# Quantized context product, residual layer norm, and a four-bit gated feed-forward

A Trainium2 kernel in raw Bass, and a series of changes to it. Each change is traced through the code, then its result is given.

The kernel normalizes and quantizes eight 128-row tiles of `x2`, multiplies them with the quantized context `ctxq`, and adds the scaled product with row and column corrections back into `x2`. A second normalization is transposed into `xT` as high and low fp16 parts, and the feed-forward takes four-bit weights that DVE unpacks, scales and transposes, with ACT and DVE or Pool forming the high and low parts. TensorE works in the eight banks of `ps`: `product` uses banks 0 to 5, the up projections banks 0 to 3, and transposes and down projections banks 4 to 7. The two batches are written out straight-line, and most of the remaining weight pieces run in `Fori(1, PAIRS)` loops on SP, ACT, DVE and PE. Every cross-engine order, and many on one engine, comes from explicit semaphore counts such as `aT_psum`, `aT_ok`, `s1_done` and `xT_lo`.

## The inputs

The reference program's inputs, by name, type and shape:

~~~text
x: float32 [2, 512, 1024]
ctx_4096: float32 [2, 1024, 1024]
L0_xattn_x1_scale: float32 [1]
L0_xattn_x1_zp: float32 [1]
L0_xattn_x2_scale: float32 [1]
L0_xattn_x2_zp: float32 [1]
L0_ffn_w1: int32 [22016, 64]
L0_ffn_s1: float32 [44032]
L0_ffn_w2: int32 [22016, 64]
L0_ffn_s2: float32 [44032]
L0_ffn_w3: int32 [22016, 64]
L0_ffn_s3: float32 [44032]
~~~

## The kernel

This version passes the check below.

~~~python
from contextlib import ExitStack
import concourse.bass as bass
from concourse import mybir
P = 128
Q = 32
NQ = P // Q
D = 1024
ROWS = 1024
NB = 2
TT = ROWS // P
TPB = TT // NB
HALF = 512
GROUP = 64
HID = 2752
NG = HID // GROUP
SLOTS = 11
PER_Q = 10
PAIRS = 5
KC = D // P
HB = HID // Q
UB = (D // 2) // Q
EPS = 1e-5
CENTER = 128.0
ROUND = float(2 ** 23)
X_SCALE = float(2 ** 10)
W_SCALE = float(2 ** 10)
H_SHIFT = 13
ALU = mybir.AluOpType
ACT = mybir.ActivationFunctionType
F32 = mybir.dt.float32
F16 = mybir.dt.float16
BF16 = mybir.dt.bfloat16
I32 = mybir.dt.int32
AX = mybir.AxisListType
RABS = bass.bass_isa.ReduceOp.absmax
def build(nc, x, ctx_in, s_x1, z_x1, s_x2, z_x2, w1, s1, w2, s2, w3, s3, out):
    x_rows = x.rearrange("b (t p) d -> p (b t) d", p=P)
    out_rows = out.rearrange("b (t p) d -> p (b t) d", p=P)
    ctx_rows = ctx_in.rearrange("b (k p) n -> p (b k) n", p=P)
    w13_rows = [w.rearrange("(h j) c -> h (j c)", j=8) for w in (w1, w3)]
    s13_rows = [s.rearrange("(b q g) -> q b g", q=Q, g=16) for s in (s1, s3)]
    w2_pairs = w2.rearrange("(b q i) c -> q b i c", q=Q, i=NG)
    s2_pairs = s2.rearrange("(b q g) -> q b g", q=Q, g=2 * NG)
    with ExitStack() as es:
        def sb(name, shape, dt):
            return es.enter_context(nc.sbuf_tensor(name, shape, dt))
        def sem(name):
            return es.enter_context(nc.semaphore(name))
        x2 = sb("x2", [P, TT, D], F32)
        xT = sb("xT", [P, 2, KC, ROWS], F16)
        w13T = sb("w13T", [P, 2, 2, 2, KC, 256], F16)
        w2T = sb("w2T", [P, 2, 2, 2, 2, HALF], F16)
        ctxq = w2T[:, :, :, :, :, :].rearrange("p a b c d n -> p (a b c d n)").bitcast(BF16) \
            .rearrange("p (k n) -> p k n", k=KC)
        hT = sb("hT", [P, 2, 2, 2, ROWS], F16)
        raw13 = sb("raw13", [P, 2, 2, NQ, 2, GROUP], I32)
        land = sb("land", [P, 4, D], F32)
        land_more = w13T[:, 1, :, :, :, :].rearrange("p m h k n -> p (m h k n)").bitcast(F32) \
            .rearrange("p (r n) -> p r n", r=4)
        ctx_at = [land[:, r, :] for r in range(4)] + [land_more[:, r, :] for r in range(4)]
        raw2 = land[:, 0:3, :].bitcast(I32)
        raw2e = raw2[:, 0, :].rearrange("p (b c) -> p b c", c=GROUP)
        raw2o = raw2[:, 1:3, :].rearrange("p t n -> p (t n)").rearrange("p (b i c) -> p b i c", i=2, c=GROUP)
        w4 = sb("w4", [P, 2, D], I32)
        wt = sb("wt", [P, 2, D], F32)
        hbuf = sb("hbuf", [P, 2, HALF], F32)
        vbuf = sb("vbuf", [P, 2, D], F32)
        aq = [hT[:, i // 2, 1, i % 2, :].bitcast(BF16) for i in range(TPB)]
        aT = sb("aT", [P, KC, HALF], BF16)
        ccol = sb("ccol", [P, 2, HALF], F32)
        s13n = hT[:, 0, 0, :, :].rearrange("p e n -> p (e n)").bitcast(F32)[:, 0:2 * HB * 4] \
            .rearrange("p (m b g) -> p m b g", m=2, g=4)
        s13 = sb("s13", [P, 2, SLOTS, 2, NQ, 4], F32)
        s2t = sb("s2t", [P, UB, 53], F32)
        s2l = sb("s2l", [P, UB, 44], F32)
        ident = sb("ident", [P, P], F32)
        identb = sb("identb", [P, P], BF16)
        ones = sb("ones", [P, P], BF16)
        cst = sb("cst", [P, 16], F32)
        stats = sb("stats", [P, TPB, 2, 6], F32)
        mv = sb("mv", [P, TPB, 2], F32)
        rst = sb("rst", [P, TPB], F32)
        lnA = sb("lnA", [P, NB, TPB], F32)
        lnB = sb("lnB", [P, NB, TPB], F32)
        ln2A = sb("ln2A", [P, NB, TPB], F32)
        rsum = sb("rsum", [P, NB, TPB], F32)
        rterm = sb("rterm", [P, NB, TPB], F32)
        smax = sb("smax", [P, 4], F32)
        gmax = sb("gmax", [P, 4], F32)
        sinv = sb("sinv", [P, 4], F32)
        sc = sb("sc", [P, 8], F32)
        ps = es.enter_context(nc.psum_tensor("ps", [P, 8, HALF], F32))
        S1, Z1, S2, Z2, R1, R2, D1, D2, S12, CS, CB, RS, TMP = range(13)
        def c(i):
            return cst[:, i:i + 1]
        CW1, CW3, CW2, SA, SH, SO = range(6)
        def k(i):
            return sc[:, i:i + 1]
        cst_in = sem("cst_in")
        x_in = [sem(f"x_in{t}") for t in range(TT)]
        ctx_in_s = [sem(f"ctx_in{r}") for r in range(8)]
        s13_in = sem("s13_in")
        s2_in = sem("s2_in")
        raw13_in = [sem("raw1_in"), sem("raw3_in")]
        raw2_in = sem("raw2_in")
        zeroed = sem("zeroed")
        consts = sem("consts")
        s13_sorted = sem("s13_sorted")
        vchain = sem("vchain")
        cst_ok = sem("cst_ok")
        smax_ok = sem("smax_ok")
        gmax_ok = sem("gmax_ok")
        sc_ok = sem("sc_ok")
        s2_scaled = sem("s2_scaled")
        var_ok = sem("var_ok")
        std_ok = sem("std_ok")
        ln1_ok = sem("ln1_ok")
        x_scaled = sem("x_scaled")
        x_rounded = sem("x_rounded")
        rterm_ok = sem("rterm_ok")
        ctx_scaled = sem("ctx_scaled")
        ctx_whole = sem("ctx_whole")
        x_whole = sem("x_whole")
        ctx_rounded = sem("ctx_rounded")
        aT_psum = sem("aT_psum")
        aT_ok = sem("aT_ok")
        s1_done = sem("s1_done")
        ccol_ok = sem("ccol_ok")
        s1_read = sem("s1_read")
        x2_ok = sem("x2_ok")
        x_plus = sem("x_plus")
        scratch_ok = sem("scratch_ok")
        xn_ok = sem("xn_ok")
        xT_psum = sem("xT_psum")
        xT_hi = sem("xT_hi")
        xT_lo = sem("xT_lo")
        unpacked = sem("unpacked")
        weighed = sem("weighed")
        turned = sem("turned")
        w_hi = sem("w_hi")
        w_lo = sem("w_lo")
        w_lo_pool = sem("w_lo_pool")
        f1_done = sem("f1_done")
        silu_ok = sem("silu_ok")
        h_ok = sem("h_ok")
        h_hi = sem("h_hi")
        h_lo = sem("h_lo")
        f2_done = sem("f2_done")
        f2_added = sem("f2_added")
        out_done = sem("out_done")
        block = es.enter_context(nc.Block())
        def piece_up_odd(v):
            return 4 + 12 * v
        def piece_down(v):
            return 8 + 12 * v
        def piece_up_even(v):
            return 12 + 12 * v
        LAST_DOWN = 4 + 12 * PAIRS
        def s1_bank(b, h, o):
            return (5 * h + o + 2 * b) % 6
        def xT_bank(m):
            return 4 + m % 4
        @block.sync
        def _(sp):
            def load_x(t):
                sp.dma_start(x2[:, t, :], x_rows[:, t, :]).then_inc(x_in[t], 16)
            def load_up(m, first):
                for quad in range(NQ):
                    row, step, n = first
                    for e in range(2):
                        src = bass.AP(w13_rows[m].tensor, (row + Q * e) * 512 + 128 * quad,
                                      [[512, Q], [step * 512, n], [1, 128]])
                        sp.dma_start(raw13[Q * quad:Q * quad + Q, m, e, 0:n, :, :].rearrange("p a j c -> p a (j c)"),
                                     src).then_inc(raw13_in[m], 16)
            def load_down(v):
                for a in range(NQ):
                    p0 = Q * a
                    even = bass.AP(w2.tensor, (5 * a + v) * GROUP, [[NG * GROUP, Q], [Q * NG * GROUP, UB], [1, GROUP]])
                    odd = bass.AP(w2.tensor, (5 * a + 21 + v) * GROUP,
                                  [[NG * GROUP, Q], [Q * NG * GROUP, UB], [1, 2 * GROUP]])
                    sp.dma_start(raw2e[p0:p0 + Q], even).then_inc(raw2_in, 16)
                    sp.dma_start(raw2o[p0:p0 + Q].rearrange("p b i c -> p b (i c)"), odd).then_inc(raw2_in, 16)
            def load_ctx(n):
                if n >= KC:
                    sp.wait_ge(ctx_rounded, n - KC + 1)
                sp.dma_start(ctx_at[n % KC], ctx_rows[:, n, :]).then_inc(ctx_in_s[n % KC], 16)
            for t in range(TPB):
                load_x(t)
            for i, a in enumerate((s_x1, z_x1, s_x2, z_x2)):
                sp.dma_start(cst[:, i:i + 1], a.partition_broadcast(P)).then_inc(cst_in, 16)
            for n in range(KC):
                load_ctx(n)
            for m in range(2):
                for a in range(NQ):
                    sp.dma_start(s13n[Q * a:Q * a + Q, m, :, :], s13_rows[m][:, :, 4 * a:4 * a + 4]).then_inc(s13_in, 16)
            load_up(0, (0, PER_Q * GROUP, NQ))
            load_up(1, (0, PER_Q * GROUP, NQ))
            for t in range(TPB, TT):
                load_x(t)
            for a in range(NQ):
                sp.dma_start(s2t[Q * a:Q * a + Q, :, :], s2_pairs[:, :, PER_Q * a:PER_Q * a + 53]).then_inc(s2_in, 16)
            for a in range(3):
                sp.dma_start(s2l[Q * a:Q * a + Q, :, :], s2_pairs[:, :, 40 + a:84 + a]).then_inc(s2_in, 16)
            for n in range(KC, 2 * KC):
                load_ctx(n)
            for m in range(2):
                sp.wait_ge(unpacked, 2 * m + 2)
                load_up(m, (GROUP, PER_Q * GROUP, NQ))
            sp.wait_ge(ctx_rounded, 2 * KC)
            load_down(0)
            with sp.Fori(1, PAIRS) as v:
                for m in range(2):
                    sp.wait_ge(unpacked, 12 * v - 8 + 2 * m + 2)
                    load_up(m, (2 * v * GROUP, PER_Q * GROUP, NQ))
                sp.wait_ge(unpacked, 12 * v)
                load_down(v)
                for m in range(2):
                    sp.wait_ge(unpacked, 12 * v + 2 * m + 2)
                    load_up(m, ((2 * v + 1) * GROUP, PER_Q * GROUP, NQ))
            for m in range(2):
                sp.wait_ge(unpacked, piece_up_odd(PAIRS - 1) + 2 * m + 2)
                load_up(m, (PAIRS * 2 * NQ * GROUP, GROUP, 3))
            sp.wait_ge(unpacked, piece_down(PAIRS - 1) + 4)
            for a in range(3):
                p0 = Q * a
                for row, dst in (((40 + a) // 2, raw2e[p0:p0 + Q]), ((40 + a + NG) // 2, raw2o[p0:p0 + Q, :, 0, :])):
                    sp.dma_start(dst, w2_pairs[:, :, row, :]).then_inc(raw2_in, 16)
            for t in range(TT):
                sp.wait_ge(f2_added, 16 * PAIRS + 2 * t + 2)
                sp.dma_start(out_rows[:, t, :], x2[:, t, :]).then_inc(out_done, 16)
            sp.wait_ge(out_done, 16 * TT)
        @block.gpsimd
        def _(pool):
            nc.gpsimd.memset(ident[:, :], 0.0).then_inc(zeroed, 1)
            nc.gpsimd.memset(identb[:, :], 0.0).then_inc(zeroed, 1)
            nc.gpsimd.memset(s13[:, :, SLOTS - 1, :, :, :], 0.0).then_inc(zeroed, 1)
            nc.gpsimd.memset(ones[:, :], 1.0).then_inc(consts, 1)
            pool.wait_ge(zeroed, 3)
            for t in (ident, identb):
                nc.gpsimd.affine_select(out=t[:, :], in_=t[:, :], compare_op=ALU.not_equal, fill=1.0, base=0,
                                        pattern=[[-1, P]], channel_multiplier=1).then_inc(consts, 1)
            pool.wait_ge(smax_ok, 2)
            nc.gpsimd.partition_all_reduce(gmax[:, 0:2], smax[:, 0:2], P, RABS).then_inc(gmax_ok, 1)
            def up_lo(first, sp_, m):
                for nib in range(2):
                    part = w13T[:, sp_, m, :, 4 * nib:4 * nib + 4, :].rearrange("p h k n -> p h (k n)")
                    pool.wait_ge(w_hi, first + nib + 1)
                    nc.gpsimd.tensor_tensor(part[:, 1, :], wt[:, nib, :], part[:, 0, :],
                                            ALU.subtract).then_inc(w_lo_pool, 1)
            def add_column_term(b, h):
                pool.wait_ge(ccol_ok, 2 * b + h + 1)
                for i in range(TPB):
                    pool.wait_ge(s1_read, 8 * b + 4 * h + i + 1)
                    cols = x2[:, TPB * b + i, HALF * h:HALF * h + HALF]
                    nc.gpsimd.tensor_tensor(cols, cols, ccol[:, h, :], ALU.add).then_inc(x2_ok, 1)
            add_column_term(0, 0)
            add_column_term(0, 1)
            up_lo(0, 0, 0)
            up_lo(2, 0, 1)
            up_lo(4, 1, 0)
            add_column_term(1, 0)
            up_lo(6, 1, 1)
            add_column_term(1, 1)
            pool.wait_ge(smax_ok, 3)
            nc.gpsimd.partition_all_reduce(gmax[:, 2:3], smax[:, 2:3], P, RABS).then_inc(gmax_ok, 1)
        @block.scalar
        def _(act):
            def std(n):
                if n == 0:
                    act.wait_ge(scratch_ok, 1)
                act.wait_ge(var_ok, n + 1)
                nc.scalar.activation(rst[:, :], mv[:, :, 1], ACT.Sqrt).then_inc(std_ok, 1)
            def scale_x(b):
                act.wait_ge(ln1_ok, b + 1)
                for i in range(TPB):
                    n = TPB * b + i
                    if n >= 2:
                        act.wait_ge(x_rounded, n - 1)
                    nc.scalar.activation(vbuf[:, n % 2, :], x2[:, n, :], ACT.Relu, scale=lnA[:, b, i:i + 1],
                                         bias=lnB[:, b, i:i + 1]).then_inc(x_scaled, 1)
            def scale_ctx(first, last):
                for n in range(first, last):
                    act.wait_ge(ctx_in_s[n % KC], 16 * (n // KC + 1))
                    nc.scalar.activation(ctx_at[n % KC], ctx_at[n % KC], ACT.Relu, scale=c(R2),
                                         bias=c(Z2)).then_inc(ctx_scaled, 1)
            def copy_aT(b, i):
                n = TPB * b + i
                act.wait_ge(aT_psum, n + 1)
                nc.scalar.copy(aT[:, :, P * i:P * i + P],
                               ps[:, 4 + i, :].bitcast(BF16).rearrange("p (k t) -> p k t", k=KC)).then_inc(aT_ok, 1)
            def add_row_terms(b):
                act.wait_ge(rterm_ok, b + 1)
                for i in range(TPB):
                    n = TPB * b + i
                    nc.scalar.activation(x2[:, n, :], x2[:, n, :], ACT.Identity,
                                         bias=rterm[:, b, i:i + 1]).then_inc(x_plus, 1)
            def col_sum(b, h):
                act.wait_ge(s1_done, 10 * b + 5 * h + 1)
                if b:
                    act.wait_ge(x2_ok, 4 * (2 * b + h - 1))
                nc.scalar.activation(ccol[:, h, :], ps[:, s1_bank(b, h, 0), :], ACT.Identity, scale=c(CS),
                                     bias=c(CB)).then_inc(ccol_ok, 1)
            def turn_x_hi(b):
                for j in range(2 * TPB):
                    n = 2 * TPB * b + j
                    tt, cc = TPB * b + j // 2, 4 * (j % 2)
                    act.wait_ge(xT_psum, n + 1)
                    nc.scalar.copy(xT[:, 0, cc:cc + 4, P * tt:P * tt + P],
                                   ps[:, xT_bank(j), :].rearrange("p (k t) -> p k t", k=4)).then_inc(xT_hi, 1)
            def up_hi(first, sp_, m):
                for nib in range(2):
                    act.wait_ge(turned, first + nib + 1)
                    nc.scalar.copy(w13T[:, sp_, m, 0, 4 * nib:4 * nib + 4, :].rearrange("p k n -> p (k n)"),
                                   wt[:, nib, :]).then_inc(w_hi, 1)
            def down_hi(first, sp_, np_):
                for par in range(2):
                    act.wait_ge(turned, first + par + 1)
                    nc.scalar.copy(w2T[0:np_, sp_, 0, :, par, :],
                                   wt[0:np_, par, :].rearrange("p (e n) -> p e n", e=2)).then_inc(w_hi, 1)
            def silu(pos, e, sp_, th):
                act.wait_ge(f1_done, pos + 1)
                nc.scalar.activation(hbuf[:, e, :], ps[:, 2 * e, :], ACT.Silu, scale=k(SA)).then_inc(silu_ok, 1)
                act.wait_ge(h_ok, pos + 1)
                nc.scalar.copy(hT[:, 0, sp_, e, HALF * th:HALF * th + HALF], hbuf[:, e, :]).then_inc(h_hi, 1)
            act.wait_ge(consts, 1)
            nc.scalar.activation(rst[:, 0:1], ones[:, 0:1], ACT.Sqrt).then_inc(scratch_ok, 1)
            std(0)
            scale_x(0)
            scale_ctx(0, 2)
            for i in range(TPB):
                copy_aT(0, i)
            scale_ctx(2, KC)
            add_row_terms(0)
            col_sum(0, 0)
            up_hi(0, 0, 0)
            col_sum(0, 1)
            std(1)
            turn_x_hi(0)
            scale_ctx(KC, KC + 4)
            up_hi(2, 0, 1)
            std(2)
            scale_x(1)
            scale_ctx(KC + 4, KC + 6)
            act.wait_ge(sc_ok, 1)
            silu(0, 0, 0, 0)
            for i in range(TPB):
                copy_aT(1, i)
            silu(1, 1, 0, 0)
            scale_ctx(KC + 6, 2 * KC)
            add_row_terms(1)
            up_hi(4, 1, 0)
            col_sum(1, 0)
            col_sum(1, 1)
            up_hi(6, 1, 1)
            std(3)
            turn_x_hi(1)
            silu(2, 0, 1, 0)
            silu(3, 1, 1, 0)
            act.wait_ge(s1_done, 20)
            down_hi(8, 0, P)
            silu(4, 0, 0, 1)
            down_hi(10, 1, P)
            silu(5, 1, 0, 1)
            act.wait_ge(f1_done, 6)
            up_hi(12, 0, 0)
            silu(6, 0, 1, 1)
            up_hi(14, 0, 1)
            silu(7, 1, 1, 1)
            with act.Fori(1, PAIRS) as v:
                act.wait_ge(f1_done, 8 * v)
                up_hi(piece_up_odd(v), 1, 0)
                silu(8 * v, 0, 0, 0)
                up_hi(piece_up_odd(v) + 2, 1, 1)
                silu(8 * v + 1, 1, 0, 0)
                act.wait_ge(f2_done, 16 * v)
                down_hi(piece_down(v), 0, P)
                silu(8 * v + 2, 0, 0, 1)
                down_hi(piece_down(v) + 2, 1, P)
                silu(8 * v + 3, 1, 0, 1)
                act.wait_ge(f1_done, 8 * v + 4)
                up_hi(piece_up_even(v), 0, 0)
                silu(8 * v + 4, 0, 1, 0)
                up_hi(piece_up_even(v) + 2, 0, 1)
                silu(8 * v + 5, 1, 1, 0)
                silu(8 * v + 6, 0, 1, 1)
                silu(8 * v + 7, 1, 1, 1)
            act.wait_ge(f2_done, 16 * PAIRS)
            down_hi(LAST_DOWN, 0, 3 * Q)
            for g in range(4):
                silu(8 * PAIRS + g, g % 2, 0, g // 2)
        @block.vector
        def _(dve):
            links = [0]
            def link(ins):
                links[0] += 1
                ins.then_inc(vchain, 1)
                dve.wait_ge(vchain, links[0])
            def mean_var(b, again):
                for i in range(TPB):
                    t = TPB * b + i
                    if again:
                        dve.wait_ge(x2_ok, 8 * b + 4 + i + 1)
                    else:
                        dve.wait_ge(x_in[t], 16)
                    for h in range(2):
                        ins = nc.vector.bn_stats(stats[:, i, h, :], x2[:, t, HALF * h:HALF * h + HALF])
                    link(ins)
                    ins = nc.vector.bn_aggr(mv[:, i, :], stats[:, i, :, :].rearrange("p h s -> p (h s)"))
                link(ins)
                nc.vector.tensor_scalar_add(mv[:, :, 1], mv[:, :, 1], EPS).then_inc(var_ok, 1)
            def norm_for_quant(b):
                dve.wait_ge(std_ok, 2 * b + 1)
                link(nc.vector.reciprocal(rst[:, :], rst[:, :]))
                link(nc.vector.tensor_scalar(lnA[:, b, :], rst[:, :], c(R1), None, ALU.mult))
                link(nc.vector.tensor_tensor(lnB[:, b, :], mv[:, :, 0], lnA[:, b, :], ALU.mult))
                nc.vector.tensor_scalar(lnB[:, b, :], lnB[:, b, :], -1.0, c(Z1), ALU.mult, ALU.add).then_inc(ln1_ok, 1)
            def round_x(b):
                for i in range(TPB):
                    n = TPB * b + i
                    dve.wait_ge(x_scaled, n + 1)
                    nc.vector.tensor_scalar(vbuf[:, n % 2, :], vbuf[:, n % 2, :], 255.0, ROUND,
                                            ALU.min, ALU.add).then_inc(x_whole, 1)
                    if b:
                        dve.wait_ge(aT_psum, i + 1)
                    dve.wait_ge(x_whole, n + 1)
                    nc.vector.tensor_scalar(aq[i], vbuf[:, n % 2, :], ROUND + CENTER, None,
                                            ALU.subtract, ALU.add,
                                            accum_out=rsum[:, b, i:i + 1]).then_inc(x_rounded, 1)
            def round_ctx(first, last):
                if first == KC:
                    dve.wait_ge(s1_done, 10)
                for n in range(first, last):
                    dve.wait_ge(ctx_scaled, n + 1)
                    nc.vector.tensor_scalar(ctxq[:, n % KC, :], ctx_at[n % KC], ROUND, ROUND + CENTER,
                                            ALU.add, ALU.subtract).then_inc(ctx_whole, 1)
                    dve.wait_ge(ctx_whole, n + 1)
                    nc.vector.tensor_scalar(ctxq[:, n % KC, :], ctxq[:, n % KC, :], 255.0 - CENTER, None,
                                            ALU.min).then_inc(ctx_rounded, 1)
            def row_terms(b):
                dve.wait_ge(x_rounded, TPB * (b + 1))
                nc.vector.tensor_scalar(rterm[:, b, :], rsum[:, b, :], c(RS), None, ALU.mult).then_inc(rterm_ok, 1)
            def residual_half(b, h):
                for i in range(TPB):
                    dve.wait_ge(x_plus, TPB * b + i + 1)
                    dve.wait_ge(s1_done, 10 * b + 5 * h + i + 2)
                    cols = x2[:, TPB * b + i, HALF * h:HALF * h + HALF]
                    nc.vector.scalar_tensor_tensor(cols, ps[:, s1_bank(b, h, i + 1), :], c(S12), cols,
                                                   ALU.mult, ALU.add).then_inc(s1_read, 1)
            def norm_and_turn(b):
                dve.wait_ge(std_ok, 2 * b + 2)
                link(nc.vector.reciprocal(rst[:, :], rst[:, :]))
                link(nc.vector.tensor_scalar(ln2A[:, b, :], rst[:, :], X_SCALE, None, ALU.mult))
                for i in range(TPB + 1):
                    n = TPB * b + i
                    if i < TPB:
                        if i >= 2:
                            dve.wait_ge(xT_psum, 2 * (n - 1))
                        nc.vector.tensor_scalar(vbuf[:, n % 2, :].rearrange("p (f a r) -> p a f r", f=8, a=NQ),
                                                x2[:, n, :].rearrange("p (a f r) -> p a f r", a=NQ, f=8), mv[:, i, 0:1],
                                                ln2A[:, b, i:i + 1], ALU.subtract, ALU.mult).then_inc(xn_ok, 1)
                    if i:
                        for j in range(2):
                            tt, cc = n - 1, 4 * j
                            dve.wait_ge(xT_hi, 2 * tt + j + 1)
                            nc.vector.tensor_tensor(xT[:, 1, cc:cc + 4, P * tt:P * tt + P],
                                                    ps[:, xT_bank(2 * tt + j), :].rearrange("p (k t) -> p k t", k=4),
                                                    xT[:, 0, cc:cc + 4, P * tt:P * tt + P],
                                                    ALU.subtract).then_inc(xT_lo, 1)
            def unpack(dst, src, nib):
                if nib == 0:
                    ins = nc.vector.tensor_scalar(dst, src, 4, None, ALU.arith_shift_right)
                else:
                    ins = nc.vector.tensor_scalar(dst, src, 28, 28, ALU.logical_shift_left, ALU.arith_shift_right)
                return ins
            def up_weights(first, s, sp_, m, loads, own_low=True):
                dve.wait_ge(raw13_in[m], loads)
                for nib in range(2):
                    if not own_low and first:
                        dve.wait_ge(turned, first + nib - 1)
                    unpack(w4[:, nib, :], raw13[:, m, :, :, :, :].rearrange("p e a j c -> p (e a j c)"),
                           nib).then_inc(unpacked, 1)
                for nib in range(2):
                    dve.wait_ge(unpacked, first + nib + 1)
                    v4 = w4[:, nib, :].rearrange("p (g c) -> p g c", c=GROUP)
                    sv = s13[:, m, bass.ds(s, 1), :, :, :].rearrange("p s e a (j n) -> p (s e a j) n", n=2)[:, :, nib:nib + 1]
                    nc.vector.tensor_tensor(v4.bitcast(F32), v4, sv.to_broadcast([P, 16, GROUP]),
                                            ALU.mult).then_inc(weighed, 1)
                for nib in range(2):
                    dve.wait_ge(weighed, first + nib + 1)
                    if not own_low and first:
                        dve.wait_ge(w_lo_pool, first + nib - 1)
                    src = w4[:, nib, :].bitcast(F32).rearrange("p (b f r) -> p f b r", b=8, f=4)
                    nc.vector.transpose(wt[:, nib, :].rearrange("p (f b r) -> p f b r", f=4, b=8),
                                        src).then_inc(turned, 1)
                if own_low:
                    for nib in range(2):
                        dve.wait_ge(w_hi, first + nib + 1)
                        nc.vector.tensor_tensor(
                            w13T[:, sp_, m, 1, 4 * nib:4 * nib + 4, :].rearrange("p k n -> p (k n)"), wt[:, nib, :],
                            w13T[:, sp_, m, 0, 4 * nib:4 * nib + 4, :].rearrange("p k n -> p (k n)"),
                            ALU.subtract).then_inc(w_lo, 1)
            def down_rest(first, sp_, np_, scale_of):
                for par in range(2):
                    dve.wait_ge(unpacked, first + par + 1)
                    v4 = w4[0:np_, par, :].rearrange("p (b c) -> p b c", c=GROUP)
                    nc.vector.tensor_tensor(v4.bitcast(F32), v4, scale_of(par).to_broadcast([np_, UB, GROUP]),
                                            ALU.mult).then_inc(weighed, 1)
                for par in range(2):
                    dve.wait_ge(weighed, first + par + 1)
                    src = w4[0:np_, par, :].bitcast(F32).rearrange("p (b e r) -> p e b r", b=UB, e=2)
                    nc.vector.transpose(wt[0:np_, par, :].rearrange("p (e b r) -> p e b r", e=2, b=UB),
                                        src).then_inc(turned, 1)
                for par in range(2):
                    dve.wait_ge(w_hi, first + par + 1)
                    nc.vector.tensor_tensor(
                        w2T[0:np_, sp_, 1, :, par, :], wt[0:np_, par, :].rearrange("p (e n) -> p e n", e=2),
                        w2T[0:np_, sp_, 0, :, par, :], ALU.subtract).then_inc(w_lo, 1)
            def down_weights(first, v, sp_):
                dve.wait_ge(raw2_in, 128 * v + 128)
                if sp_ == 0:
                    src = ((raw2e[:, :, :], 0), (raw2o[:, :, 0, :], 1))
                else:
                    src = ((raw2e[:, :, :], 1), (raw2o[:, :, 1, :], 0))
                for par, (packed, nib) in enumerate(src):
                    unpack(w4[:, par, :].rearrange("p (b c) -> p b c", c=GROUP), packed, nib).then_inc(unpacked, 1)
                down_rest(first, sp_, P, lambda par: s2t[:, :, bass.ds(2 * v + (NG * par + sp_), 1)])
            def hidden(pos, e, sp_, th):
                dve.wait_ge(silu_ok, pos + 1)
                nc.vector.scalar_tensor_tensor(hbuf[:, e, :], ps[:, 2 * e + 1, :], k(SH), hbuf[:, e, :],
                                               ALU.mult, ALU.mult).then_inc(h_ok, 1)
                dve.wait_ge(h_hi, pos + 1)
                cols = slice(HALF * th, HALF * th + HALF)
                nc.vector.tensor_tensor(hT[:, 1, sp_, e, cols], hbuf[:, e, :], hT[:, 0, sp_, e, cols],
                                        ALU.subtract).then_inc(h_lo, 1)
            def add_down(base):
                for j in range(16):
                    dve.wait_ge(f2_done, base + j + 1)
                    dst = x2[:, j // 2, j % 2:D:2]
                    nc.vector.scalar_tensor_tensor(dst, ps[:, 4 + j % 4, :], k(SO), dst,
                                                   ALU.mult, ALU.add).then_inc(f2_added, 1)
            def powers(lo, hi):
                g, r = gmax[:, lo:hi], sinv[:, lo:hi]
                link(nc.vector.tensor_scalar(g, g, float(2.0 ** -40), None, ALU.max))
                link(nc.vector.tensor_scalar(g.bitcast(I32), g.bitcast(I32), 0x7F800000, None, ALU.bitwise_and))
                link(nc.vector.reciprocal(r, g))
                link(nc.vector.tensor_scalar(sc[:, CW1 + lo:CW1 + hi], r, W_SCALE, None, ALU.mult))
            def down_scales():
                dve.wait_ge(s2_in, 112)
                link(nc.vector.memset(smax[:, 3:4], 0.0))
                nc.vector.tensor_reduce(smax[:, 2:3], s2t[:, :, :].rearrange("p b g -> p (b g)"), AX.X,
                                        ALU.max, apply_absolute_value=True)
                link(nc.vector.tensor_reduce(smax[0:3 * Q, 3:4], s2l[0:3 * Q, :, :].rearrange("p b g -> p (b g)"),
                                             AX.X, ALU.max, apply_absolute_value=True))
                nc.vector.tensor_tensor(smax[:, 2:3], smax[:, 2:3], smax[:, 3:4], ALU.max).then_inc(smax_ok, 1)
                dve.wait_ge(gmax_ok, 2)
                powers(2, 3)
                nc.vector.tensor_scalar(s2t[:, :, :], s2t[:, :, :], k(CW2), None, ALU.mult)
                nc.vector.tensor_scalar(s2l[0:3 * Q, :, :], s2l[0:3 * Q, :, :], sc[0:3 * Q, CW2:CW2 + 1], None,
                                        ALU.mult)
                nc.vector.tensor_scalar(k(SO), k(SO), gmax[:, 2:3], float(2 ** H_SHIFT) / W_SCALE,
                                        ALU.mult, ALU.mult).then_inc(s2_scaled, 1)
            mean_var(0, False)
            dve.wait_ge(cst_in, 64)
            link(nc.vector.reciprocal(c(R1), c(S1)))
            link(nc.vector.reciprocal(c(R2), c(S2)))
            link(nc.vector.tensor_scalar(c(D1), c(Z1), -1.0, CENTER, ALU.mult, ALU.add))
            link(nc.vector.tensor_scalar(c(D2), c(Z2), -1.0, CENTER, ALU.mult, ALU.add))
            link(nc.vector.tensor_tensor(c(S12), c(S1), c(S2), ALU.mult))
            link(nc.vector.tensor_tensor(c(CS), c(S12), c(D1), ALU.mult))
            link(nc.vector.tensor_tensor(c(RS), c(S12), c(D2), ALU.mult))
            nc.vector.tensor_scalar(c(CB), c(RS), c(D1), float(D), ALU.mult, ALU.mult).then_inc(cst_ok, 1)
            norm_for_quant(0)
            round_x(0)
            row_terms(0)
            round_ctx(0, 6)
            dve.wait_ge(s13_in, 128)
            for m in range(2):
                nc.vector.tensor_reduce(smax[:, m:m + 1], s13n[:, m, :, :].rearrange("p b g -> p (b g)"), AX.X,
                                        ALU.max, apply_absolute_value=True).then_inc(smax_ok, 1)
            round_ctx(6, KC)
            dve.wait_ge(gmax_ok, 1)
            powers(0, 2)
            nc.vector.tensor_scalar(k(SA), gmax[:, 0:1], 1.0 / (X_SCALE * W_SCALE), None, ALU.mult)
            nc.vector.tensor_scalar(k(SH), sinv[:, 0:1], 1.0 / (X_SCALE * W_SCALE * 2 ** H_SHIFT), None, ALU.mult)
            nc.vector.tensor_tensor(k(SO), gmax[:, 0:1], gmax[:, 1:2], ALU.mult).then_inc(sc_ok, 1)
            for m in range(2):
                nc.vector.tensor_scalar(
                    s13[:, m, 0:2 * PAIRS, :, :, :].rearrange("p s e a g -> p a (s e) g"),
                    s13n[:, m, 0:80, :].rearrange("p (a s) g -> p a s g", a=NQ), k(CW1 + m), None,
                    ALU.mult).then_inc(s13_sorted, 1)
                dve.wait_ge(zeroed, 3)
                nc.vector.tensor_scalar(
                    s13[:, m, 2 * PAIRS, :, 0:3, :].rearrange("p e a g -> p a e g"),
                    s13n[:, m, 80:86, :].rearrange("p (a e) g -> p a e g", a=3), k(CW1 + m), None,
                    ALU.mult).then_inc(s13_sorted, 1)
            residual_half(0, 0)
            dve.wait_ge(s13_sorted, 4)
            up_weights(0, 0, 0, 0, 128, False)
            residual_half(0, 1)
            mean_var(0, True)
            norm_and_turn(0)
            up_weights(2, 0, 0, 1, 128, False)
            mean_var(1, False)
            norm_for_quant(1)
            round_x(1)
            row_terms(1)
            hidden(0, 0, 0, 0)
            round_ctx(KC, KC + 4)
            hidden(1, 1, 0, 0)
            round_ctx(KC + 4, KC + 6)
            round_ctx(KC + 6, 2 * KC)
            up_weights(4, 1, 1, 0, 256, False)
            residual_half(1, 0)
            up_weights(6, 1, 1, 1, 256, False)
            residual_half(1, 1)
            mean_var(1, True)
            norm_and_turn(1)
            hidden(2, 0, 1, 0)
            hidden(3, 1, 1, 0)
            down_scales()
            dve.wait_ge(s2_scaled, 1)
            dve.wait_ge(w_lo_pool, 8)
            down_weights(8, 0, 0)
            hidden(4, 0, 0, 1)
            down_weights(10, 0, 1)
            hidden(5, 1, 0, 1)
            up_weights(12, 2, 0, 0, 384)
            hidden(6, 0, 1, 1)
            up_weights(14, 2, 0, 1, 384)
            hidden(7, 1, 1, 1)
            add_down(0)
            with dve.Fori(1, PAIRS) as v:
                up_weights(piece_up_odd(v), 2 * v + 1, 1, 0, 256 * v + 256)
                hidden(8 * v, 0, 0, 0)
                up_weights(piece_up_odd(v) + 2, 2 * v + 1, 1, 1, 256 * v + 256)
                hidden(8 * v + 1, 1, 0, 0)
                down_weights(piece_down(v), v, 0)
                hidden(8 * v + 2, 0, 0, 1)
                down_weights(piece_down(v) + 2, v, 1)
                hidden(8 * v + 3, 1, 0, 1)
                up_weights(piece_up_even(v), 2 * v + 2, 0, 0, 256 * v + 384)
                hidden(8 * v + 4, 0, 1, 0)
                up_weights(piece_up_even(v) + 2, 2 * v + 2, 0, 1, 256 * v + 384)
                hidden(8 * v + 5, 1, 1, 0)
                hidden(8 * v + 6, 0, 1, 1)
                hidden(8 * v + 7, 1, 1, 1)
                add_down(16 * v)
            dve.wait_ge(raw2_in, 128 * PAIRS + 96)
            for par, src in enumerate((raw2e, raw2o[:, :, 0, :])):
                for a in range(3):
                    nib = (40 + a + NG * par) % 2
                    p0 = Q * a
                    ins = unpack(w4[p0:p0 + Q, par, :].rearrange("p (b c) -> p b c", c=GROUP), src[p0:p0 + Q], nib)
                ins.then_inc(unpacked, 1)
            down_rest(LAST_DOWN, 0, 3 * Q, lambda par: s2l[0:3 * Q, :, NG * par:NG * par + 1])
            for g in range(4):
                hidden(8 * PAIRS + g, g % 2, 0, g // 2)
            add_down(16 * PAIRS)
        @block.tensor
        def _(pe):
            def turn_a(b):
                if b:
                    pe.wait_ge(xT_lo, 2 * TPB * b)
                for i in range(TPB):
                    n = TPB * b + i
                    pe.wait_ge(x_rounded, n + 1)
                    bank = ps[:, 4 + i, :].bitcast(BF16)
                    for kk in range(KC):
                        ins = nc.tensor.transpose(bank[:, P * kk:P * kk + P], aq[i][:, P * kk:P * kk + P],
                                                  identb[:, :])
                    ins.then_inc(aT_psum, 1)
            def product_tile(b, h, o, kk):
                w = ones[:, :] if o == 0 else aT[:, kk, P * (o - 1):P * o]
                return nc.tensor.matmul(ps[:, s1_bank(b, h, o), :], w, ctxq[:, kk, HALF * h:HALF * h + HALF],
                                        start=(kk == 0), stop=(kk == KC - 1))
            def product(b):
                pe.wait_ge(aT_ok, TPB * (b + 1))
                if b:
                    pe.wait_ge(h_ok, 2)
                for kk in range(KC):
                    pe.wait_ge(ctx_rounded, KC * b + kk + 1)
                    for o in range(5):
                        ins = product_tile(b, 0, o, kk)
                        if kk == KC - 1:
                            ins.then_inc(s1_done, 1)
                for o in range(5):
                    if o == 1:
                        pe.wait_ge(ccol_ok, 2 * b + 1)
                    if o >= 2:
                        pe.wait_ge(s1_read, 8 * b + o - 1)
                    for kk in range(KC):
                        ins = product_tile(b, 1, o, kk)
                    ins.then_inc(s1_done, 1)
            def turn_x(b):
                for i in range(TPB):
                    n = TPB * b + i
                    pe.wait_ge(xn_ok, n + 1)
                    for j in range(2):
                        m = 2 * n + j
                        if i >= 2:
                            pe.wait_ge(xT_lo, m - 3)
                        for f in range(4):
                            at = P * (4 * (f // 2) + 2 * j + f % 2)
                            ins = nc.tensor.transpose(ps[:, xT_bank(m), P * f:P * f + P], vbuf[:, n % 2, at:at + P],
                                                      ident[:, :])
                        ins.then_inc(xT_psum, 1)
            def up_one(e, m, sp_, th):
                for kk in range(KC):
                    for wp, xp in ((0, 0), (0, 1), (1, 0)):
                        ins = nc.tensor.matmul(ps[:, 2 * e + m, :], w13T[:, sp_, m, wp, kk, P * e:P * e + P],
                                               xT[:, xp, kk, HALF * th:HALF * th + HALF],
                                               start=(kk == 0 and wp == 0 and xp == 0), stop=(kk == KC - 1 and wp == 1))
                return ins
            def up(e, sp_, th):
                up_one(e, 0, sp_, th)
                up_one(e, 1, sp_, th).then_inc(f1_done, 1)
            def down_part(j, sp_, first, last):
                t, par = j // 2, j % 2
                for e in range(2):
                    for hp, wp in ((0, 0), (0, 1), (1, 0)):
                        ins = nc.tensor.matmul(ps[:, 4 + j % 4, :], hT[:, hp, sp_, e, P * t:P * t + P],
                                               w2T[:, sp_, wp, e, par, :],
                                               start=(first and e == 0 and hp == 0 and wp == 0),
                                               stop=(last and e == 1 and hp == 1))
                return ins
            def down(base, f1_base, w_ready):
                pe.wait_ge(w_lo, w_ready - 8)
                pe.wait_ge(h_lo, f1_base - 1)
                for j in range(4):
                    down_part(j, 0, True, False)
                pe.wait_ge(h_lo, f1_base)
                for j in range(4):
                    down_part(j, 1, False, True).then_inc(f2_done, 1)
                for j in range(4, 16):
                    pe.wait_ge(f2_added, base + j - 3)
                    down_part(j, 0, True, False)
                    down_part(j, 1, False, True).then_inc(f2_done, 1)
            pe.wait_ge(consts, 3)
            turn_a(0)
            product(0)
            turn_x(0)
            pe.wait_ge(xT_lo, 2 * TPB)
            pe.wait_ge(s1_read, 8)
            pe.wait_ge(w_lo_pool, 2)
            up_one(0, 0, 0, 0)
            up_one(1, 0, 0, 0)
            pe.wait_ge(w_lo_pool, 4)
            for e in range(2):
                up_one(e, 1, 0, 0).then_inc(f1_done, 1)
            turn_a(1)
            product(1)
            pe.wait_ge(s1_read, 12)
            pe.wait_ge(w_lo_pool, 6)
            up_one(0, 0, 1, 0)
            pe.wait_ge(s1_read, 13)
            up_one(1, 0, 1, 0)
            pe.wait_ge(ccol_ok, 4)
            pe.wait_ge(w_lo_pool, 8)
            up_one(0, 1, 1, 0).then_inc(f1_done, 1)
            turn_x(1)
            pe.wait_ge(s1_read, 14)
            up_one(1, 1, 1, 0).then_inc(f1_done, 1)
            pe.wait_ge(xT_lo, 4 * TPB)
            for g in range(4):
                pe.wait_ge(h_ok, 4 + g - 1)
                up(g % 2, g // 2, 1)
            down(0, 8, piece_down(0) + 4)
            with pe.Fori(1, PAIRS) as v:
                pe.wait_ge(w_lo, 12 * v - 4)
                for g in range(8):
                    if g == 4:
                        pe.wait_ge(w_lo, 12 * v)
                    pe.wait_ge(h_ok, 8 * v + g - 1)
                    up(g % 2, g // 4, (g // 2) % 2)
                pe.wait_ge(f2_added, 16 * v)
                down(16 * v, 8 * v + 8, 12 * v + 12)
            pe.wait_ge(w_lo, LAST_DOWN - 8)
            for g in range(4):
                pe.wait_ge(h_ok, 8 * PAIRS + g - 1)
                up(g % 2, 0, g // 2)
            pe.wait_ge(w_lo, LAST_DOWN - 6)
            for j in range(16):
                pe.wait_ge(f2_added, 16 * PAIRS + j - 3)
                if j % 8 == 0:
                    pe.wait_ge(h_lo, 8 * PAIRS + 2 + j // 4)
                down_part(j, 0, True, True).then_inc(f2_done, 1)
_INS = ["x", "ctx_4096", "L0_xattn_x1_scale", "L0_xattn_x1_zp", "L0_xattn_x2_scale", "L0_xattn_x2_zp",
        "L0_ffn_w1", "L0_ffn_s1", "L0_ffn_w2", "L0_ffn_s2", "L0_ffn_w3", "L0_ffn_s3"]
def kernel(**inputs):
    import numpy as np
    import concourse.bacc as bacc
    from concourse.bass_utils import run_bass_kernel_spmd
    nc = bacc.Bacc("TRN2", target_bir_lowering=False, num_devices=1)
    arrays, args = {}, []
    for name in _INS:
        a = np.ascontiguousarray(inputs[name])
        arrays[f"in_{name}"] = a
        args.append(nc.dram_tensor(f"in_{name}", a.shape, mybir.dt.from_np(a.dtype), kind="ExternalInput").ap())
    out = nc.dram_tensor("out_0", (2, 512, 1024), F32, kind="ExternalOutput").ap()
    build(nc, *args, out)
    r = run_bass_kernel_spmd(nc, [arrays], core_ids=[0])
    return r.results[0]["out_0"]
~~~

## The check

Each version is built for the chip and then run in the instruction-level simulator with its race detector on. The run must end, and the outputs must be finite and agree with the reference within bounds. A version can fail by a data race (a PSUM bank conflict among them), a semaphore race, a deadlock, NaN or inf, wrong values, a read of memory that it has not written, or a refusal by the build. The simulator fills memory that was never written with NaN and refuses most reads of bytes that still belong to an earlier tile.

## Change 1, to the kernel above

~~~diff
--- before.py
+++ after.py
@@ -259,8 +259,8 @@
             up_lo(2, 0, 1)
             up_lo(4, 1, 0)
             add_column_term(1, 0)
+            add_column_term(1, 1)
             up_lo(6, 1, 1)
-            add_column_term(1, 1)
             pool.wait_ge(smax_ok, 3)
             nc.gpsimd.partition_all_reduce(gmax[:, 2:3], smax[:, 2:3], P, RABS).then_inc(gmax_ok, 1)
         @block.scalar
@@ -287,7 +287,7 @@
                 n = TPB * b + i
                 act.wait_ge(aT_psum, n + 1)
                 nc.scalar.copy(aT[:, :, P * i:P * i + P],
-                               ps[:, 4 + i, :].bitcast(BF16).rearrange("p (k t) -> p k t", k=KC)).then_inc(aT_ok, 1)
+                               ps[:, 6 + n % 2, :].bitcast(BF16).rearrange("p (k t) -> p k t", k=KC)).then_inc(aT_ok, 1)
             def add_row_terms(b):
                 act.wait_ge(rterm_ok, b + 1)
                 for i in range(TPB):
@@ -340,14 +340,13 @@
             up_hi(2, 0, 1)
             std(2)
             scale_x(1)
-            scale_ctx(KC + 4, KC + 6)
+            scale_ctx(KC + 4, 2 * KC)
+            for i in range(TPB):
+                copy_aT(1, i)
             act.wait_ge(sc_ok, 1)
             silu(0, 0, 0, 0)
-            for i in range(TPB):
-                copy_aT(1, i)
+            add_row_terms(1)
             silu(1, 1, 0, 0)
-            scale_ctx(KC + 6, 2 * KC)
-            add_row_terms(1)
             up_hi(4, 1, 0)
             col_sum(1, 0)
             col_sum(1, 1)
@@ -604,15 +603,15 @@
             norm_for_quant(1)
             round_x(1)
             row_terms(1)
+            round_ctx(KC, KC + 3)
             hidden(0, 0, 0, 0)
-            round_ctx(KC, KC + 4)
+            round_ctx(KC + 3, KC + 6)
             hidden(1, 1, 0, 0)
-            round_ctx(KC + 4, KC + 6)
             round_ctx(KC + 6, 2 * KC)
             up_weights(4, 1, 1, 0, 256, False)
             residual_half(1, 0)
+            residual_half(1, 1)
             up_weights(6, 1, 1, 1, 256, False)
-            residual_half(1, 1)
             mean_var(1, True)
             norm_and_turn(1)
             hidden(2, 0, 1, 0)
@@ -659,12 +658,14 @@
         @block.tensor
         def _(pe):
             def turn_a(b):
-                if b:
-                    pe.wait_ge(xT_lo, 2 * TPB * b)
                 for i in range(TPB):
                     n = TPB * b + i
                     pe.wait_ge(x_rounded, n + 1)
-                    bank = ps[:, 4 + i, :].bitcast(BF16)
+                    if i >= 2:
+                        pe.wait_ge(aT_ok, n - 1)
+                    elif b:
+                        pe.wait_ge(xT_lo, 2 * TPB * b)
+                    bank = ps[:, 6 + n % 2, :].bitcast(BF16)
                     for kk in range(KC):
                         ins = nc.tensor.transpose(bank[:, P * kk:P * kk + P], aq[i][:, P * kk:P * kk + P],
                                                   identb[:, :])
@@ -697,23 +698,25 @@
                     pe.wait_ge(xn_ok, n + 1)
                     for j in range(2):
                         m = 2 * n + j
-                        if i >= 2:
+                        if i == 1:
+                            pe.wait_ge(aT_ok, TPB * (b + 1))
+                        elif i:
                             pe.wait_ge(xT_lo, m - 3)
                         for f in range(4):
                             at = P * (4 * (f // 2) + 2 * j + f % 2)
                             ins = nc.tensor.transpose(ps[:, xT_bank(m), P * f:P * f + P], vbuf[:, n % 2, at:at + P],
                                                       ident[:, :])
                         ins.then_inc(xT_psum, 1)
-            def up_one(e, m, sp_, th):
-                for kk in range(KC):
-                    for wp, xp in ((0, 0), (0, 1), (1, 0)):
-                        ins = nc.tensor.matmul(ps[:, 2 * e + m, :], w13T[:, sp_, m, wp, kk, P * e:P * e + P],
-                                               xT[:, xp, kk, HALF * th:HALF * th + HALF],
-                                               start=(kk == 0 and wp == 0 and xp == 0), stop=(kk == KC - 1 and wp == 1))
-                return ins
-            def up(e, sp_, th):
-                up_one(e, 0, sp_, th)
-                up_one(e, 1, sp_, th).then_inc(f1_done, 1)
+            def up(e, sp_, th, second_ready=0):
+                for m in range(2):
+                    if m and second_ready:
+                        pe.wait_ge(w_lo_pool, second_ready)
+                    for kk in range(KC):
+                        for wp, xp in ((0, 0), (0, 1), (1, 0)):
+                            ins = nc.tensor.matmul(ps[:, 2 * e + m, :], w13T[:, sp_, m, wp, kk, P * e:P * e + P],
+                                                   xT[:, xp, kk, HALF * th:HALF * th + HALF],
+                                                   start=(kk == 0 and wp == 0 and xp == 0), stop=(kk == KC - 1 and wp == 1))
+                ins.then_inc(f1_done, 1)
             def down_part(j, sp_, first, last):
                 t, par = j // 2, j % 2
                 for e in range(2):
@@ -742,24 +745,17 @@
             pe.wait_ge(xT_lo, 2 * TPB)
             pe.wait_ge(s1_read, 8)
             pe.wait_ge(w_lo_pool, 2)
-            up_one(0, 0, 0, 0)
-            up_one(1, 0, 0, 0)
-            pe.wait_ge(w_lo_pool, 4)
-            for e in range(2):
-                up_one(e, 1, 0, 0).then_inc(f1_done, 1)
+            up(0, 0, 0, 4)
             turn_a(1)
+            up(1, 0, 0)
             product(1)
             pe.wait_ge(s1_read, 12)
+            pe.wait_ge(ccol_ok, 4)
             pe.wait_ge(w_lo_pool, 6)
-            up_one(0, 0, 1, 0)
-            pe.wait_ge(s1_read, 13)
-            up_one(1, 0, 1, 0)
-            pe.wait_ge(ccol_ok, 4)
-            pe.wait_ge(w_lo_pool, 8)
-            up_one(0, 1, 1, 0).then_inc(f1_done, 1)
+            up(0, 1, 0, 8)
             turn_x(1)
-            pe.wait_ge(s1_read, 14)
-            up_one(1, 1, 1, 0).then_inc(f1_done, 1)
+            pe.wait_ge(s1_read, 16)
+            up(1, 1, 0)
             pe.wait_ge(xT_lo, 4 * TPB)
             for g in range(4):
                 pe.wait_ge(h_ok, 4 + g - 1)
~~~

The change routes the `turn_a` transposes through banks 6 and 7 of `ps` with `aT_ok` waits, merges `up_one` into `up`, and reorders work on the PE, ACT, DVE and Pool queues. Two things are to be checked: whether banks 6 and 7 are free at each write by `turn_a` and `turn_x`, and whether every wait up to `product(1)` and `up(0, 1, 0, 8)` can be met in the new queue orders.

`turn_a` writes and `copy_aT` reads bank `6 + n % 2`. For `i >= 2`, `pe.wait_ge(aT_ok, n - 1)` covers copy `n - 2`, that bank's previous reader. For n = 4 and 5, `xT_lo` must be 8, so all first-batch subtractions, each behind its `xT_hi` copy, have left the banks. `turn_x` takes banks 4 and 5 at `i` = 0, and 6 and 7 at `i` = 1, where `aT_ok` of 4 or 8 covers the last copies; later writes wait `m - 3`, the same bank's subtraction. `product` stays within `% 6`. Banks 6 and 7 are free at each write.

`copy_aT(1, i)` needs `x_rounded` 5 to 8, which `scale_x(1)` and `round_x(1)` feed ahead of any `silu`. `f1_done` 1 precedes `turn_a(1)` and `f1_done` 2 follows it, so both `silu` calls proceed. `hidden(1, 1, 0, 0)` stands behind chunk 13, already scaled on ACT.

`product(1)` then finds `aT_ok` 8, `h_ok` 2 and, in turn, `ctx_rounded` 16. `residual_half(1, 1)` raises `s1_read` to 16 before `up_weights(6, 1, 1, 1, 256, False)`, so Pool passes both column terms and `up_lo(6, 1, 1)` brings `w_lo_pool` to 8 for `up(0, 1, 0, 8)`. The waits for `s1_read` 12 and `ccol_ok` 4 free its banks 0 and 1, and `s1_read` 16 frees banks 2 and 3 for `up(1, 1, 0)`.

Verdict: it passes the check.

Result: the version passed the check.

## Change 2, on top of change 1

~~~diff
--- before.py
+++ after.py
@@ -287,7 +287,7 @@
                 n = TPB * b + i
                 act.wait_ge(aT_psum, n + 1)
                 nc.scalar.copy(aT[:, :, P * i:P * i + P],
-                               ps[:, 6 + n % 2, :].bitcast(BF16).rearrange("p (k t) -> p k t", k=KC)).then_inc(aT_ok, 1)
+                               ps[:, 4 + i, :].bitcast(BF16).rearrange("p (k t) -> p k t", k=KC)).then_inc(aT_ok, 1)
             def add_row_terms(b):
                 act.wait_ge(rterm_ok, b + 1)
                 for i in range(TPB):
~~~

The change makes `copy_aT` read bank `4 + i` of `ps` in place of bank `6 + n % 2`, and leaves `turn_a` as it stands. Two things are to be checked: whether each `copy_aT` reads the bank that `turn_a` filled before the matching `aT_psum` increment, and whether the `aT_ok` waits in `turn_a` and `turn_x` order each bank's next write after its last read.

`turn_a(0)` places its four groups of transposes in banks 6, 7, 6, 7, with one `aT_psum` increment each. `copy_aT(0, i)` waits `aT_psum` for n + 1 and reads banks 4, 5, 6, 7. Copies 2 and 3 meet their data. Copy 0 reads bank 4 when `aT_psum` of 1 vouches for bank 6 only.

The PE writers of bank 4 are `product(0)`, where `s1_bank(0, 0, 4)` is 4, then `turn_x`, `product(1)` and `down_part`. All are queued behind `turn_a(0)`, and `product(0)` starts with `aT_ok` at 4, which needs copy 0 itself. ACT and DVE only read `ps`. Copy 0 therefore reads a bank that nothing has written, and the simulator refuses it; a chip would pass leftover PSUM contents into `aT`.

At n = 2 `turn_a` waits `aT_ok` for 1. That proves copy 0 finished, but it read bank 4, so the transposes of tile 0 in bank 6 are overwritten unread. `turn_x` at `i == 1` waits for all four copies, so no write overtakes a read there. The lost tiles are a second fault, behind the first copy's read.

Verdict: it reads memory that it has not written, or goes out of bounds.

Result: the version read memory that it had not written, or went out of bounds.

~~~text
RuntimeError: Attempt to read data for psum tensor ps (id: 1) accessed memory that's uninitialized
~~~

## Change 3, on top of change 1

~~~diff
--- before.py
+++ after.py
@@ -440,11 +440,17 @@
                 nc.vector.tensor_scalar(rterm[:, b, :], rsum[:, b, :], c(RS), None, ALU.mult).then_inc(rterm_ok, 1)
             def residual_half(b, h):
                 for i in range(TPB):
-                    dve.wait_ge(x_plus, TPB * b + i + 1)
                     dve.wait_ge(s1_done, 10 * b + 5 * h + i + 2)
                     cols = x2[:, TPB * b + i, HALF * h:HALF * h + HALF]
                     nc.vector.scalar_tensor_tensor(cols, ps[:, s1_bank(b, h, i + 1), :], c(S12), cols,
                                                    ALU.mult, ALU.add).then_inc(s1_read, 1)
+                dve.wait_ge(ccol_ok, 2 * b + h + 1)
+                dve.wait_ge(rterm_ok, b + 1)
+                for i in range(TPB):
+                    dve.wait_ge(s1_read, 8 * b + 4 * h + i + 1)
+                    cols = x2[:, TPB * b + i, HALF * h:HALF * h + HALF]
+                    nc.vector.scalar_tensor_tensor(cols, cols, rterm[:, b, i:i + 1], ccol[:, h, :],
+                                                   ALU.add, ALU.add).then_inc(x2_ok, 1)
             def norm_and_turn(b):
                 dve.wait_ge(std_ok, 2 * b + 2)
                 link(nc.vector.reciprocal(rst[:, :], rst[:, :]))
@@ -462,10 +468,10 @@
                             tt, cc = n - 1, 4 * j
                             dve.wait_ge(xT_hi, 2 * tt + j + 1)
                             nc.vector.tensor_tensor(xT[:, 1, cc:cc + 4, P * tt:P * tt + P],
-                                                    ps[:, xT_bank(2 * tt + j), :].rearrange("p (k t) -> p k t", k=4),
+                                                    ps[:, 6 + j, :].rearrange("p (k t) -> p k t", k=4),
                                                     xT[:, 0, cc:cc + 4, P * tt:P * tt + P],
                                                     ALU.subtract).then_inc(xT_lo, 1)
-            def unpack(dst, src, nib):
+            def unpack(dst, src, nib, piece=None):
                 if nib == 0:
                     ins = nc.vector.tensor_scalar(dst, src, 4, None, ALU.arith_shift_right)
                 else:
~~~

The change drops the `x_plus` wait from `residual_half`, adds there a pass that adds `rterm` and `ccol` and increments `x2_ok`, and makes `norm_and_turn` read bank `6 + j`. Two things are to be checked: whether `x2` receives each row and column term once, ordered against `add_row_terms` and `add_column_term`, and whether bank `6 + j` holds the transposes that `turn_x` wrote for that `tt`.

`add_row_terms(0)` on ACT still rewrites each `x2[:, n, :]` with `rterm` added and raises `x_plus`. The first loop of `residual_half(0, 0)` reads and writes columns 0 to 511 of tile 0, and its remaining wait is `s1_done` for 2. That count comes from `product(0)`, which needed `aT_ok` 4 and `ctx_rounded` 8. On ACT these reach back to `copy_aT` and `scale_ctx(2, KC)`, and `add_row_terms(0)` is queued after both.

The Trainium skill's architecture page says that engines run in parallel and synchronize only through semaphores. DVE may thus read tile 0 before or during ACT's write, and one of the two sums can be lost. This is a data race on `x2`.

The added pass then adds `rterm` and `ccol` again beside `add_row_terms` and `add_column_term`, and `x2_ok` gains 8 per half instead of 4. As for the banks, `turn_x` fills 4 and 5 for even `tt`, and 6 and 7 for odd, so `6 + j` is wrong for every even `tt`. Both faults stand later on the DVE queue than the `x2` read of tile 0 in `residual_half(0, 0)`, which is met first.

Verdict: it fails with a data race.

Result: the version failed with a data race.

~~~text
RaceCondition: Single-core race (core 0)
READ(x2) without proper synchronization with prior op WRITE(x2) which is Activation instruction #19, but this READ is only synchronized with Activation instructions through #18.
Prior Instruction I-480 : ACT Activation wait:S[rterm_ok]>=1 out=[dt.float32@x2_set:[[8192, 128], [1, 1024]]] in=[dt.float32@x2_set:[[8192, 128], [1, 1024]], dt.float32@rterm_set:[[8, 128], [1, 1]], 1, 0] func=ActivationFunctionType.Identity  update:S[x_plus]++1
[cut]
~~~

## Change 4, on top of change 1

~~~diff
--- before.py
+++ after.py
@@ -576,12 +576,8 @@
             for m in range(2):
                 nc.vector.tensor_reduce(smax[:, m:m + 1], s13n[:, m, :, :].rearrange("p b g -> p (b g)"), AX.X,
                                         ALU.max, apply_absolute_value=True).then_inc(smax_ok, 1)
-            round_ctx(6, KC)
             dve.wait_ge(gmax_ok, 1)
             powers(0, 2)
-            nc.vector.tensor_scalar(k(SA), gmax[:, 0:1], 1.0 / (X_SCALE * W_SCALE), None, ALU.mult)
-            nc.vector.tensor_scalar(k(SH), sinv[:, 0:1], 1.0 / (X_SCALE * W_SCALE * 2 ** H_SHIFT), None, ALU.mult)
-            nc.vector.tensor_tensor(k(SO), gmax[:, 0:1], gmax[:, 1:2], ALU.mult).then_inc(sc_ok, 1)
             for m in range(2):
                 nc.vector.tensor_scalar(
                     s13[:, m, 0:2 * PAIRS, :, :, :].rearrange("p s e a g -> p a (s e) g"),
@@ -592,26 +588,27 @@
                     s13[:, m, 2 * PAIRS, :, 0:3, :].rearrange("p e a g -> p a e g"),
                     s13n[:, m, 80:86, :].rearrange("p (a e) g -> p a e g", a=3), k(CW1 + m), None,
                     ALU.mult).then_inc(s13_sorted, 1)
+            round_ctx(0, KC)
+            dve.wait_ge(s13_sorted, 4)
             residual_half(0, 0)
-            dve.wait_ge(s13_sorted, 4)
             up_weights(0, 0, 0, 0, 128, False)
             residual_half(0, 1)
+            up_weights(2, 0, 0, 1, 128, False)
             mean_var(0, True)
             norm_and_turn(0)
-            up_weights(2, 0, 0, 1, 128, False)
+            down_scales()
             mean_var(1, False)
             norm_for_quant(1)
             round_x(1)
             row_terms(1)
-            round_ctx(KC, KC + 3)
             hidden(0, 0, 0, 0)
-            round_ctx(KC + 3, KC + 6)
+            round_ctx(KC, KC + 4)
             hidden(1, 1, 0, 0)
-            round_ctx(KC + 6, 2 * KC)
+            round_ctx(KC + 4, 2 * KC)
             up_weights(4, 1, 1, 0, 256, False)
             residual_half(1, 0)
+            up_weights(6, 1, 1, 1, 256, False)
             residual_half(1, 1)
-            up_weights(6, 1, 1, 1, 256, False)
             mean_var(1, True)
             norm_and_turn(1)
             hidden(2, 0, 1, 0)
~~~

The change removes the DVE writes of `SA`, `SH` and `SO` with the `sc_ok` increment, adds `round_ctx(0, KC)` after the scale sorting, adds an early `down_scales()`, and reorders later DVE work. Two things are to be checked: whether `gmax_ok` can reach 2 while the DVE queue stands at the early `down_scales()`, and whether `sc_ok` reaches 1 before `silu(0, 0, 0, 0)` with its scales written.

On Pool the second `gmax_ok` increment stands behind `up_lo(4, 1, 0)`, which waits `w_hi` for 5. ACT gives that in `up_hi(4, 1, 0)` after `turned` 5, from `up_weights(4, 1, 1, 0, 256, False)`, queued on DVE behind the early `down_scales()`. That wait for 2 closes a circle. The diff also deletes the line ending `.then_inc(sc_ok, 1)`, so `act.wait_ge(sc_ok, 1)` stays unmet and `SA` is unwritten.

DVE meets another fault before either. `round_ctx(0, 6)` still runs ahead of the scale reductions and raises `ctx_rounded` to 6. From its first increment, `product(0)` may read `ctxq[:, 0, :]` in its `kk` = 0 matmuls. The added `round_ctx(0, KC)` writes `ctxq[:, 0, :]` again.

Its wait `ctx_scaled` for 1 was met long before, and `if first == KC:` skips the `s1_done` wait because `first` is 0. The newest PE work that DVE knows of is `turn_a(0)`, through ACT's `copy_aT` and the `ctx_scaled` counts. The matmuls follow that work. `ctxq` lies in `w2T`, so DVE overwrites `w2T` while PE may still read it: a data race, earlier on DVE's queue than the `gmax_ok` wait for 2 and than the `ln1_ok` of 2 that ACT needs before it reaches its `sc_ok` wait.

Verdict: it fails with a data race.

Result: the version failed with a data race.

~~~text
RaceCondition: Single-core race (core 0)
WRITE(w2T) without proper synchronization with prior op READ(w2T) which is PE instruction #37, but this WRITE is only synchronized with PE instructions through #32.
Prior Instruction I-1799 :  PE Matmult out=[dt.float32@ps_set+2048:[[4096, 128], [1, 512]]] in=[dt.bfloat16@w2T_set:[[8192, 128], [1, 512]], dt.bfloat16@aT_set+384:[[4096, 128], [1, 128]]] start_tensor_calc=True stop_tensor_calc=False tile_size=(128, 128) tile_position=(0, 0) 
[cut]
~~~

## Change 5, to the kernel above

~~~diff
--- before.py
+++ after.py
@@ -287,7 +287,7 @@
                 n = TPB * b + i
                 act.wait_ge(aT_psum, n + 1)
                 nc.scalar.copy(aT[:, :, P * i:P * i + P],
-                               ps[:, 4 + i, :].bitcast(BF16).rearrange("p (k t) -> p k t", k=KC)).then_inc(aT_ok, 1)
+                               ps[:, 6 + n % 2, :].bitcast(BF16).rearrange("p (k t) -> p k t", k=KC)).then_inc(aT_ok, 1)
             def add_row_terms(b):
                 act.wait_ge(rterm_ok, b + 1)
                 for i in range(TPB):
@@ -340,14 +340,13 @@
             up_hi(2, 0, 1)
             std(2)
             scale_x(1)
-            scale_ctx(KC + 4, KC + 6)
+            scale_ctx(KC + 4, 2 * KC)
+            for i in range(TPB):
+                copy_aT(1, i)
             act.wait_ge(sc_ok, 1)
             silu(0, 0, 0, 0)
-            for i in range(TPB):
-                copy_aT(1, i)
+            add_row_terms(1)
             silu(1, 1, 0, 0)
-            scale_ctx(KC + 6, 2 * KC)
-            add_row_terms(1)
             up_hi(4, 1, 0)
             col_sum(1, 0)
             col_sum(1, 1)
~~~

The change makes `copy_aT` read bank `6 + n % 2` of `ps`, and on ACT moves the remaining `scale_ctx` and `copy_aT(1, i)` ahead of `silu(0, 0, 0, 0)` and `add_row_terms(1)` ahead of `silu(1, 1, 0, 0)`. Two things are to be checked: whether the new ACT order leaves every wait satisfiable against the DVE and PE queues, and whether `copy_aT` reads the bank `turn_a` filled for that `aT_psum` count.

On ACT, `scale_ctx(KC + 4, 2 * KC)` uses loads that need `ctx_rounded` 8 at most, all from the first batch. `copy_aT(1, i)` needs `turn_a(1)`, which PE reaches after both `f1_done` increments, with `x_rounded` 5 to 8 from `round_x(1)`, ahead of `hidden(0, 0, 0, 0)`. `add_row_terms(1)` needs `rterm_ok` 2, also ahead of it. `silu(1, 1, 0, 0)` needs `h_ok` 2, behind `round_ctx(KC, KC + 4)`, whose chunks are scaled. Every wait can be met.

`turn_a(0)` writes bank `4 + i`: 4, 5, 6, 7. `copy_aT(0, 0)` waits `aT_psum` for 1, which vouches for bank 4, and reads bank 6. PE writes bank 6 at `i` = 2 after `x_rounded` 3 alone. That count reaches back on ACT to the third `scale_x(0)` instruction, while the copy is queued after all four and after `scale_ctx(0, 2)`.

Nothing orders ACT's read and PE's write of bank 6 over the same partitions. The Trainium skill's PSUM page says the hardware does not arbitrate such an overlap and raises a collision error. Should the copy come first, it would also read an unwritten bank; the missing order is a fault whichever arrives first.

Verdict: it fails with a data race.

Result: the version failed with a data race.

~~~text
PsumBankConflict: PSUM bank conflict (core 0): PE WRITE(ps) and the earlier Activation READ(ps) both use PSUM bank 6, partitions 0-31, and nothing orders them: the earlier instruction is Activation instruction #9 and engine PE is only synchronized with Activation instructions through #5. Two engines may not access one 2048-byte PSUM bank within the same 32-partition quadrant at the same time, reads included and whether or not their bytes overlap (here partitions 0-127 on Activation and 0-127 on PE): the bank is one single-ported RAM per partition and the hardware does not arbitrate. On trn2 the NEFF runs to completion and NRT reports TRAINIUM_NC_ERROR_TYPE_PSUM_COLLISION (NRT_EXEC_COMPLETED_WITH_ERR, code 1004), a colliding read can return corrupted data and a colliding Activation or DVE write is mostly dropped; measured for every pairing of a PE write, an Activation read or write and a DVE read or write in one block, clean across quadrants and across banks. Order the two with a semaphore wait, or put them on different banks. (neuron-cc's scheduler fences such pairs, in a pass concourse does not run; Tile serializes the accesses to each PSUM bank.)
[cut]
~~~
